# Edge-conditioned graph convolution followed by two relational graph convolutions

A Trainium2 kernel in Tile, and a series of changes to it. Each change is traced through the code, then its result is given.

A prologue builds edge tables, packs each edge's destination, type and source into integer keys in `srcI`, layer-normalises the first node chunks into DRAM segments as three BF parts, and computes a flag that chooses a fast or a general branch. In the fast branch `fast_l0` walks the edges in quads through `stage_a`, `stage_b` and `stage_c`: TensorE transposes edge attributes and runs the matmuls, ScalarE evaluates the exponential and logarithm of the softplus, and VectorE completes it and builds one-hot, duplicate and index tiles. A key-ordered list `todo` interleaves the remaining node chunks and the preparation of layer 1, including the DRAM copy `pkd` of the keys and gathers from it through `flat`. `node_stage` sums the four DRAM accumulators `acc_d`, normalises, and stores `h1d` and `x1d`, after which the relational layers work on SBUF accumulators such as `acc1`. Tile derives all semaphores from the tracked tile accesses, and rotating slots in each pool bound how far stages overlap.

## The inputs

The reference program's inputs, by name, type and shape:

~~~text
x: float32 [12500, 128]
src: int32 [212500]
dst: int32 [212500]
edge_attr_128: float32 [212500, 128]
edge_type_8: int32 [212500]
L0_gnn_W1: float32 [128, 128]
L0_gnn_b1: float32 [128]
L0_gnn_W2: float32 [128, 128]
L0_gnn_b2: float32 [128]
L1_gnn_basis1: float32 [4, 128, 128]
L1_gnn_comp1: float32 [8, 4]
L1_gnn_root1: float32 [128, 128]
L1_gnn_bias1: float32 [128]
L1_gnn_basis2: float32 [4, 128, 128]
L1_gnn_comp2: float32 [8, 4]
L1_gnn_root2: float32 [128, 128]
L1_gnn_bias2: float32 [128]
~~~

## The kernel

This version passes the check below. Parts that the changes do not touch are left out, as marked.

~~~python
from bisect import insort
from contextlib import ExitStack
import concourse.bass as bass
import concourse.tile as tile
from concourse import mybir
from concourse.masks import make_identity
from concourse._compat import with_exitstack
F32 = mybir.dt.float32
BF = mybir.dt.bfloat16
I32 = mybir.dt.int32
I16 = mybir.dt.int16
AF = mybir.ActivationFunctionType
OP = mybir.AluOpType
ET = mybir.EngineType
PSUM = bass.MemoryType.PSUM
DRAM = bass.MemoryType.DRAM
P = 128
R = 8
NBASIS = 4
WIN = 16
EPS = 1e-5
BIG = 1.0e6
@with_exitstack
def gnn_kernel(ctx: ExitStack, tc: tile.TileContext, x, src, dst, ea, et, W1, b1, W2, b2,
               basis1, comp1, root1, bias1, basis2, comp2, root2, bias2, out):
    nc = tc.nc
    N, F = x.shape
    E = src.shape[0]
    assert F == P
    NB = -(-N // P)
    NPAD = NB * P
    NROW = NPAD + P
    T = -(-E // P)
    NFULL = E // P
    REM = E - NFULL * P
    CH = -(-T // P)
    TP = CH * P
    G = -(-T // 8)
    NACC = 4
    NKEY = -(-8 * (N + 1) // P) * P
# ... lines 41 to 44 left out
    NQ = -(-NB * P // 8)
    CQ = -(-NQ // P)
    PKR = TP + 4
    RUN = 400
    LRUN = 392
    WROW = 288
    const = ctx.enter_context(tc.tile_pool(name="const", bufs=1))
    dram = ctx.enter_context(tc.tile_pool(name="dram", bufs=1, space=DRAM))
    ident = const.tile([P, P], F32, name="ident")
    nc.scalar.preload_act_table_set("natural_log_exp_and_others")
    make_identity(nc, ident)
    iota = const.tile([P, P], F32, name="iota")
    nc.gpsimd.iota(iota, pattern=[[1, P]], base=0, channel_multiplier=0, allow_small_or_imprecise_dtypes=True)
    pcol = const.tile([P, 1], F32, name="pcol")
    nc.gpsimd.iota(pcol, pattern=[[0, 1]], base=0, channel_multiplier=1, allow_small_or_imprecise_dtypes=True)
    tri = const.tile([P, P], F32, name="tri")
    nc.vector.tensor_scalar(tri, iota, pcol, None, op0=OP.is_le)
    zero = const.tile([P, 1024], F32, name="zero")
    acc_d = [dram.tile([NROW, P], F32, name=f"acc{k}") for k in range(NACC)]
# ... lines 64 to 69 left out
    srcT = const.tile([P, TP], F32, name="srcT")
    srcI = const.tile([P, TP], I32, name="srcI")
    dstT = const.tile([P, TP], F32, name="dstT")
    typT = const.tile([P, TP], F32, name="typT")
    wtab = srcT
    ftab = const.tile([P, max(TP + 8, 1024)], F32, name="ftab")
    basI = const.tile([1, C2 * P], I32, name="basI")
    sd16 = dram.tile([TP, 2, P], I16, name="sd16")
    pkd = dram.tile([PKR + 1, P], I32, name="pkd")
    krd = dram.tile([C2 * P, RUN], BF, name="krd")
    loopd = dram.tile([2, CQ * P * 8], F32, name="loopd")
    h0p = dram.tile([NROW, 3 * P], BF, name="h0p")
    h1d = dram.tile([NROW, P], F32, name="h1d")
    gd = dram.tile([NROW, P], F32, name="gd")
    x1d = dram.tile([NPAD, P], F32, name="x1d")
    W1s = const.tile([P, P], F32, name="W1s")
    W2s = const.tile([P, P], F32, name="W2s")
    root1s = const.tile([P, P], F32, name="root1s")
    root2s = const.tile([P, P], F32, name="root2s")
    Wr1 = const.tile([P, R, P], F32, name="Wr1")
    Wr2 = const.tile([P, R, P], F32, name="Wr2")
    cols = const.tile([P, 4], F32, name="cols")
    b2p = const.tile([3, 4, P], BF, name="b2p")
    ones3 = const.tile([3, P], BF, name="ones3")
    flagI = const.tile([1, 1], I32, name="flagI")
    bs1 = const.tile([P, NBASIS, P], F32, name="bs1")
    bs2 = const.tile([P, NBASIS, P], F32, name="bs2")
    coef1 = const.tile([P, NBASIS, NB], F32, name="coef1")
    coef2 = const.tile([P, NBASIS, NB], F32, name="coef2")
    nc.gpsimd.memset(coef1, 0.0)
    nc.gpsimd.memset(coef2, 0.0)
    tq = const.tile([P, max(CH, C2, CQ)], F32, name="tq")
    for c in range(max(CH, C2, CQ)):
        nc.gpsimd.tensor_scalar(tq[:, c:c + 1], pcol, float(P * c), None, op0=OP.add)
    def col(v):
        return v.rearrange("(p o) -> p o", o=1)
    def ln_stats(pool, xt, nb, mv, bs=None):
        st = pool.tile([P, 4, 6], F32, name="lnst")
        for b in bs or range(nb):
            nc.vector.bn_stats(st[:, b, :], xt[:, b, :])
            nc.vector.bn_aggr(mv[:, b, :], st[:, b, :])
    def ln_root(mv, sd):
        nc.vector.tensor_scalar(sd, mv[:, :, 1], EPS, None, op0=OP.add)
        nc.scalar.activation(sd, sd, AF.Ln)
        nc.scalar.activation(sd, sd, AF.Exp, scale=-0.5)
    def ln_inverse(mv, sd, rs):
        nc.vector.tensor_copy(rs[:, :, 0], sd)
        nc.vector.scalar_tensor_tensor(rs[:, :, 1], mv[:, :, 0], -1.0, sd, op0=OP.mult, op1=OP.mult)
    def ln_scales(pool, mv, rs, n):
        sd = pool.tile([P, n], F32, name="lnsd")
        ln_root(mv, sd)
        ln_inverse(mv, sd, rs)
    def layernorm_stats(pool, xt, nb):
        mv = pool.tile([P, nb, 2], F32, name="lnmv")
        rs = pool.tile([P, nb, 2], F32, name="lnrs")
# ... lines 125 to 129 left out
    def load_index(pool, name, a, eng):
        t = pool.tile([P, CH, P], I32, name="tm_" + name, bufs=1)
# ... lines 132 to 137 left out
        if REM:
            lr = pool.tile([1, P], I32, name="lr_" + name, bufs=1)
# ... lines 140 to 143 left out
    def load_dst(pool, eng):
        t = pool.tile([P, CH, WROW], I32, name="tm_dst", bufs=1)
# ... lines 146 to 158 left out
    def index_table(pool, pps, t, tab, copy):
        f = pool.tile([P, CH, P], F32, name="tmf", bufs=1)
        nc.vector.tensor_copy(f, t)
        for c0 in range(0, CH, 4):
            n = min(4, CH - c0)
            ps = pps.tile([P, 512], F32, name="pt")
            for c in range(n):
                nc.tensor.transpose(ps[:, c * P:(c + 1) * P], f[:, c0 + c, :], ident)
            copy(tab[:, c0 * P:(c0 + n) * P], ps[:, :n * P])
    eye = [nc.sync, nc.scalar]
    LAG = 128
    SEGG = 13
    GN = [8 * P * g * N // E for g in range(G + 1)]
    segs = []
    for g0 in range(0, G, SEGG):
# ... lines 174 to 176 left out
        segs.append((g0, g1, lo, hi, dram.tile([hi - lo, 3 * P], BF, name=f"h0s{g0}")))
    NCK = -(-NB // 4)
    RS = -(-512 * E // (N * P))
    RO = -(-LAG * E // (N * P))
    ready = [RS * (c + 1) + RO for c in range(NCK)]
    NRD = sum(r < T for r in ready)
    NSEG = len(segs)
# ... lines 184 to 195 left out
    def h0_steps(pool, xt, rs, c, stores, eng):
# ... lines 197 to 199 left out
        def norm():
            h = pool.tile([P, 4, P], F32, name="h")
            hp = pool.tile([P, 4, 3, P], BF, name="hp")
# ... lines 203 to 206 left out
        def rest():
            st["hr"] = hr = pool.tile([P, 4, P], F32, name="hr")
            nc.vector.tensor_sub(hr[:, :nb, :], st["h"][:, :nb, :], st["hp"][:, :nb, 0, :])
        def second():
            nc.scalar.copy(st["hp"][:, :nb, 1, :], st["hr"][:, :nb, :])
# ... lines 212 to 218 left out
    def h0_parts(*a):
        for f in h0_steps(*a):
            f()
    def seg_stores(b0, nb):
        return [(d, b0 * P - lo) for _, _, lo, hi, d in segs if lo <= b0 * P and (b0 + nb) * P <= hi]
    NHEAD = -(-min(segs[0][3], NPAD) // 512)
    mnrow = (typT, dstT)
    ready2 = [r - 4 * (c + 1) for c, r in enumerate(ready)]
    with tc.tile_pool(name="pro", bufs=1) as pro, tc.tile_pool(name="props", bufs=2, space=PSUM) as pps:
# ... lines 228 to 232 left out
        xh = pro.tile([P, NHEAD, 4, P], F32, name="xh")
# ... lines 234 to 238 left out
        b2r = pro.tile([3, P], F32, name="b2r")
        nc.gpsimd.dma_start(b2r, b2.rearrange("(o f) -> o f", o=1).to_broadcast([3, P]))
        lv = pro.tile([P, 2 * NSEG + NRD], F32, name="lv")
# ... lines 242 to 244 left out
        sel0 = pro.tile([P, P], F32, name="sel0")
        nc.vector.memset(sel0, 0.0)
        nc.vector.memset(sel0[0:1, :], 1.0)
        cnts = pro.tile([P, 16], F32, name="cnts")
        nc.vector.memset(cnts, 0.0)
        ones = pro.tile([P, 1], F32, name="ones")
# ... lines 251 to 253 left out
        psb = pps.tile([P, 512], F32, name="pt")
        nc.tensor.matmul(psb[:3, :P], cols[:, 0:1].to_broadcast([P, 3]), W2s, start=True, stop=True)
        nc.vector.tensor_add(b2r, b2r, psb[:3, :P])
        hi = pro.tile([3, 3, P], BF, name="b2hi")
        rem = pro.tile([3, 2, P], F32, name="b2rem")
# ... lines 259 to 263 left out
        sel = pro.tile([3, 2, P], F32, name="b2sel")
# ... lines 265 to 274 left out
        for c0 in range(0, T, 512):
            n = min(512, T - c0)
            ps = pps.tile([P, 512], F32, name="pt")
            nc.tensor.matmul(ps[:, :n], sel0, dstT[:, c0:c0 + n], start=True, stop=True)
            nc.scalar.copy(ftab[:, c0:c0 + n], ps[:, :n])
        scr = pro.tile([P, TP], F32, name="scr")
# ... lines 281 to 292 left out
        hi2 = pro.tile([P, CH, 2], I32, name="hi2")
# ... lines 294 to 298 left out
        own = pro.tile([P, CH, P], F32, name="own")
        nlast = pro.tile([P, CH, P], F32, name="nlast")
# ... lines 301 to 314 left out
        psf = pps.tile([P, 512], F32, name="pt")
        nc.tensor.matmul(psf[:1, :16], ones, cnts, start=True, stop=True)
        fl = pro.tile([1, 2], F32, name="fl")
        nc.vector.tensor_reduce(fl[:, 0:1], psf[:1, :15], axis=mybir.AxisListType.X, op=OP.add)
        nc.vector.tensor_scalar(fl[:, 0:1], fl[:, 0:1], float(sum(seen)), None, op0=OP.is_equal)
        nc.vector.scalar_tensor_tensor(flagI, psf[:1, 15:16], float(N), fl[:, 0:1], op0=OP.is_equal, op1=OP.mult)
        assert len(seen) < 16
        r16 = pro.tile([P, CH, 2, P], I16, name="r16")
# ... lines 323 to 325 left out
        mvh = pro.tile([P, NHEAD * 4, 2], F32, name="mvh")
        rsh = pro.tile([P, NHEAD * 4, 2], F32, name="rsh")
# ... lines 328 to 331 left out
        for c in range(NHEAD):
            h0_parts(pro, xh[:, c], rsh[:, 4 * c:4 * c + 4], c, seg_stores, nc.sync)
        index_table(pro, pps, ts_, srcT, nc.scalar.copy)
        nc.vector.tensor_scalar(cols[:, 3:4], cols[:, 0:1], -1.0, None, op0=OP.mult)
        kI = srcI.rearrange("p (c e) -> p c e", e=P)
        nc.vector.scalar_tensor_tensor(kI, td, 8.0, ty, op0=OP.mult, op1=OP.add)
        nc.vector.tensor_scalar(kI, kI, 14, None, op0=OP.logical_shift_left)
        nc.vector.tensor_tensor(kI, kI, ts_, op=OP.bitwise_or)
        edge = pro.tile([P, 2, P], I32, name="edge")
        nc.gpsimd.memset(edge[:, 0, :], 0x7fffffff)
        nc.gpsimd.memset(edge[:, 1, :], ((8 * N) << 14) | NPAD)
        nc.sync.dma_start(pkd[0:1, :], edge[0:1, 0, :])
        nc.sync.dma_start(pkd[TP + 1:, :], edge[:PKR - TP, 1, :])
        fmI = pro.tile([P, CH], I32, name="fmI")
        fm = pro.tile([P, CH], F32, name="fm")
        i0 = pro.tile([P, CH], F32, name="i0")
        nc.vector.tensor_scalar(fmI, td[:, :, 0], -P, None, op0=OP.bitwise_and)
        nc.vector.tensor_scalar(fm, fmI, 1.0, None, op0=OP.add)
        nc.vector.tensor_add(nlast, nlast, td)
        for c in range(CH):
            nc.vector.scalar_tensor_tensor(scr[:, :P], nlast[:, c, :], fm[:, c:c + 1], iota, op0=OP.subtract,
                                           op1=OP.is_ge, accum_out=i0[:, c:c + 1])
        mn = pro.tile([P, 2, CH], F32, name="mn")
        nc.vector.scalar_tensor_tensor(mn[:, 0, :], fmI, -1.0 / P, tq[:, :CH], op0=OP.mult, op1=OP.add)
        nc.vector.tensor_tensor(mn[:, 1, :], fmI, i0, op=OP.add)
        nc.vector.scalar_tensor_tensor(mn[:, 1, :], i0, float(P), mn[:, 1, :], op0=OP.is_lt, op1=OP.mult)
        for s in range(2):
            for c0 in range(0, CH, 4):
                n = min(4, CH - c0)
                ps = pps.tile([P, 512], F32, name="pt")
                for c in range(n):
                    nc.tensor.matmul(ps[:, c * P:(c + 1) * P], mn[:, s, c0 + c:c0 + c + 1].to_broadcast([P, P]), ident,
                                     start=True, stop=True)
                nc.scalar.copy(mnrow[s][:, c0 * P:(c0 + n) * P], ps[:, :n * P])
        for d in (h1d, gd):
            nc.sync.dma_start(d[NPAD:NROW, :], zero[:, :P])
    def h0_chunk(pool, c, stores):
        xt = pool.tile([P, 4, P], F32, name="xt")
        nb = h0_load(xt, c)
        h0_parts(pool, xt, layernorm_stats(pool, xt, nb), c, stores, nc.sync)
# ... lines 372 to 380 left out
    def mix_weights(pool, basis, comp, Wr, bs):
        nc.sync.dma_start(bs, basis.rearrange("b i o -> i b o"))
        cb = pool.tile([P, R * NBASIS], F32, name="cb")
        cbs.append(cb)
        nc.sync.dma_start(cb, comp.rearrange("(o r) b -> o (r b)", o=1).to_broadcast([P, R * NBASIS]))
        def one(r, ks=range(NBASIS)):
            for k in ks:
                j = r * NBASIS + k
                if k == 0:
                    nc.vector.tensor_scalar(Wr[:, r, :], bs[:, 0, :], cb[:, j:j + 1], None, op0=OP.mult)
                else:
                    nc.vector.scalar_tensor_tensor(Wr[:, r, :], bs[:, k, :], cb[:, j:j + 1], Wr[:, r, :],
                                                   op0=OP.mult, op1=OP.add)
        return one
    def node_stage(acc, x1):
        with tc.tile_pool(name="nd", bufs=3) as nd:
            scales = {}
            def stats(i):
                nb = min(4, NB - 4 * i)
                o, w = 4 * i * P, nb * P
                nc.gpsimd.memset(acc[:, o:o + w], 0.0)
                tl = []
                for k in range(NACC):
                    t = nd.tile([P, 4, P], F32, name=f"a{k}")
                    nc.sync.dma_start(t[:, :nb, :], acc_d[k][o:o + w, :].rearrange("(b p) f -> p b f", p=P))
                    tl.append(t)
                xs = x1[:, o:o + w].rearrange("p (b f) -> p b f", f=P)
                nc.gpsimd.tensor_add(tl[0][:, :nb, :], tl[0][:, :nb, :], tl[1][:, :nb, :])
                nc.vector.tensor_add(tl[2][:, :nb, :], tl[2][:, :nb, :], tl[3][:, :nb, :])
                nc.vector.tensor_add(xs, tl[0][:, :nb, :], tl[2][:, :nb, :])
                mv = nd.tile([P, nb, 2], F32, name="n_mv")
                sd = nd.tile([P, nb], F32, name="n_sd")
                ln_stats(nd, xs, nb, mv)
                ln_root(mv, sd)
                scales[i] = (xs, mv, sd)
            def norm(i):
                nb = min(4, NB - 4 * i)
                o, w = 4 * i * P, nb * P
                xs, mv, sd = scales.pop(i)
                rs = nd.tile([P, nb, 2], F32, name="n_rs")
                ln_inverse(mv, sd, rs)
                h = nd.tile([P, 4, P], F32, name="h1")
                for b in range(nb):
                    nc.scalar.activation(h[:, b, :], xs[:, b, :], AF.Relu, bias=rs[:, b, 1:2], scale=rs[:, b, 0:1])
                return nc.scalar.dma_start(h1d[o:o + w, :].rearrange("(b p) f -> p b f", p=P), h[:, :nb, :])
            for i in range(NCK + 1):
                if i < NCK:
                    stats(i)
                if i >= 1:
                    last = norm(i - 1)
            with tc.issue_after(last.ins):
                for b0 in range(0, NB, 8):
                    nb = min(8, NB - b0)
                    nc.scalar.dma_start(x1d[b0 * P:(b0 + nb) * P, :].rearrange("(b p) f -> p b f", p=P),
                                      x1[:, b0 * P:(b0 + nb) * P].rearrange("p (b f) -> p b f", f=P))
    def loop_sum(pool, pps, h, coef, bs, pr, b0, n):
        w = n * P
        for b in range(NBASIS):
# ... lines 439 to 441 left out
            pt = pps.tile([P, 512], F32, name="mt")
# ... lines 443 to 447 left out
    def own_block(acc, loops, pool, pps, b0, n):
        o, w = b0 * P, n * P
        h = pool.tile([P, 4, P], F32, name="oh1", bufs=1)
        nc.sync.dma_start(h[:, :n, :], h1d[o:o + w, :].rearrange("(b p) f -> p b f", p=P))
        pt = pps.tile([P, 512], F32, name="mt")
        for b in range(n):
            nc.tensor.transpose(pt[:, b * P:(b + 1) * P], h[:, b, :], ident)
        hT = zero[:, 0:512] if loops else pool.tile([P, 512], F32, name="hT")
        nc.scalar.copy(hT[:, :w], pt[:, :w])
        pr = pps.tile([P, 512], F32, name="ml")
# ... lines 458 to 461 left out
    def mid_block(acc, acc2, loops, pool, pps, b0, n):
        o, w = b0 * P, n * P
        g = pool.tile([P, 512], F32, name="mg")
        nc.scalar.activation(g[:, :w], acc[:, o:o + w], AF.Relu, bias=cols[:, 1:2])
        pt = pps.tile([P, 512], F32, name="mt")
        for b in range(n):
            nc.tensor.transpose(pt[:, b * P:(b + 1) * P], g[:, b * P:(b + 1) * P], ident)
        gn = pool.tile([P, 4, P], F32, name="mgn")
        nc.scalar.copy(gn.rearrange("p b f -> p (b f)")[:, :w], pt[:, :w])
        nc.sync.dma_start(gd[o:o + w, :].rearrange("(b p) f -> p b f", p=P), gn[:, :n, :])
        def init():
            pr = pps.tile([P, 512], F32, name="ml")
# ... lines 474 to 478 left out
    def mid_stage(acc, acc2):
        with tc.tile_pool(name="ms", bufs=2) as ms, tc.tile_pool(name="msps", bufs=2, space=PSUM) as mps:
# ... lines 481 to 483 left out
    def fin_block(acc, pool, pps, b0, n):
        o, w = b0 * P, n * P
        pt = pps.tile([P, 512], F32, name="mt")
        for b in range(n):
            nc.tensor.transpose(pt[:, b * P:(b + 1) * P], acc[:, o + b * P:o + (b + 1) * P], ident)
        xx = pool.tile([P, 512], F32, name="mg")
        nc.sync.dma_start(xx[:, :w].rearrange("p (b f) -> p b f", f=P),
                          x1d[o:o + w, :].rearrange("(b p) f -> p b f", p=P))
        ot = pool.tile([P, 4, P], F32, name="mgn").rearrange("p b f -> p (b f)")
# ... lines 493 to 500 left out
    def fin_stage(acc):
        with tc.tile_pool(name="fs", bufs=3) as fs, tc.tile_pool(name="fsps", bufs=2, space=PSUM) as fps:
            for b0 in range(0, NB, 4):
                fin_block(acc, fs, fps, b0, min(4, NB - b0))
    def fast_l0():
        with tc.tile_pool(name="f0", bufs=2) as f0, tc.tile_pool(name="f0ps", bufs=2, space=PSUM) as fps:
            fp = f0.tile([P, G], F32, name="fp", bufs=1)
            nc.vector.tensor_scalar(fp, ftab[:, 0:8 * G].rearrange("p (g k) -> p g k", k=8)[:, :, 0], pcol, None,
                                    op0=OP.add)
            dmy = f0.tile([P, T], F32, name="dmy", bufs=1)
            nc.vector.tensor_scalar(dmy, srcT[:, :T], -1.0, float(NPAD), op0=OP.mult, op1=OP.add)
            nc.vector.tensor_scalar(dmy, dmy, pcol, None, op0=OP.add)
            bseg = f0.tile([1, G], I32, name="bseg", bufs=1)
# ... lines 514 to 523 left out
            def load(g):
                t0 = 8 * g
                n = min(8, T - t0)
                nf = min(n, NFULL - t0)
                if g % SEGG == 0:
                    m = min(SEGG, G - g)
                    _, vals = nc.values_load_multi_w_load_instructions(
                        bseg[0:1, g:g + m], engines=[ET.SP], min_val=0, max_val=segs[g // SEGG][3] - segs[g // SEGG][2] - P,
                        skip_runtime_bounds_check_because="checked by the flag")
                    regs.update({g + i: v for i, v in enumerate(vals)})
                a = f0.tile([P, 8, P], F32, name="ea", bufs=3)
                if nf < n:
                    nc.vector.memset(a[:, nf, :], 0.0)
                if nf:
                    nc.sync.dma_start(a[:, :nf, :], ea[t0 * P:(t0 + nf) * P, :].rearrange("(k p) f -> p k f", p=P))
                if nf < n:
                    nc.sync.dma_start(a[:REM, nf, :], ea[NFULL * P:E, :])
                rows = f0.tile([P, 8, 2, P], I16, name="rows", bufs=3)
                nc.sync.dma_start(rows[:, :n].rearrange("p k s e -> p (k s e)"),
                                  sd16[t0:t0 + n].rearrange("(o k) s e -> o (k s e)", o=1).to_broadcast([P, n * 2 * P]))
                hw = f0.tile([P, 3, P], BF, name="hw", bufs=3)
                lo, hi, hd = segs[g // SEGG][2:]
                nc.sync.dma_start(hw.rearrange("p s f -> p (s f)"), hd[bass.ds(regs[g], P), :])
                grp[g] = (a, rows, hw)
            ust, mst = {}, {}
            anchor = []
            def stage_a(i):
                g, q0, n = quads[i]
                if g not in grp:
                    if g == 2:
                        with tc.issue_after(anchor[0].ins):
                            load(g)
                    else:
                        load(g)
                a, rows, hw = grp[g]
                k0 = q0 % 8
                w = n * P
                pt = fps.tile([P, 512], F32, name="pt", bufs=2)
                for k in range(n):
                    nc.tensor.transpose(pt[:, k * P:(k + 1) * P], a[:, k0 + k, :], ident)
                aT = f0.tile([P, 512], F32, name="aT")
                nc.scalar.copy(aT[:, :w], pt[:, :w])
                pz = fps.tile([P, 512], F32, name="pz", bufs=2)
                nc.tensor.matmul(pz[:, :w], W1s, aT[:, :w], start=True, stop=True)
                ex = f0.tile([P, 512], F32, name="ex")
                nc.scalar.activation(ex[:, :w], pz[:, :w], AF.Abs, bias=cols[:, 0:1])
                nc.scalar.activation(ex[:, :w], ex[:, :w], AF.Exp, scale=-1.0)
                nc.scalar.activation(ex[:, :w], ex[:, :w], AF.Ln, bias=0.5, scale=0.5)
                u = f0.tile([P, 512], F32, name="u")
                anchor[:] = [nc.vector.scalar_tensor_tensor(u[:, :w], pz[:, :w], cols[:, 3:4], ex[:, :w], op0=OP.max,
                                                            op1=OP.add)]
                oh = f0.tile([P, 4, P], BF, name="oh")
                nc.vector.tensor_scalar(oh[:, :n, :], rows[:, k0:k0 + n, 1, :], fp[:, g:g + 1], None, op0=OP.is_equal)
                eq = f0.tile([P, 4, P], F32, name="eq", bufs=3)
                cnt = f0.tile([P, 4], F32, name="cnt", bufs=3)
                for k in range(n):
                    nc.vector.scalar_tensor_tensor(eq[:, k, :], rows[:, k0 + k, 0, :], srcT[:, q0 + k:q0 + k + 1], tri,
                                                   op0=OP.is_equal, op1=OP.mult, accum_out=cnt[:, k:k + 1])
                idf = f0.tile([P, 4], F32, name="idf", bufs=3)
                nc.vector.scalar_tensor_tensor(idf[:, :n], cnt[:, :n], 1.0, dmy[:, q0:q0 + n], op0=OP.is_gt,
                                               op1=OP.mult)
                idx = f0.tile([P, 4], I32, name="idx", bufs=12)
                nc.vector.tensor_add(idx[:, :n], idf[:, :n], srcT[:, q0:q0 + n])
                ust[i] = (u, oh, eq, idx)
            def stage_b(i):
                g, q0, n = quads[i]
                hw = grp[g][2]
                u, oh, eq, idx = ust[i]
                w = n * P
                px = fps.tile([P, 4, P], F32, name="px", bufs=1)
                for k in range(n):
                    for s in range(3):
                        nc.tensor.matmul(px[:, k, :], oh[:, k, :], hw[:, s, :], start=s == 0, stop=s == 2)
                hx = f0.tile([P, 4, P], F32, name="hx")
                nc.scalar.copy(hx[:, :n, :], px[:, :n, :])
                pe = fps.tile([P, 4, P], F32, name="pe", bufs=2)
                nc.tensor.matmul(pe[:, :n, :], ones3, b2p[:, :n, :], start=True, stop=False, skip_group_check=True)
                for k in range(n):
                    nc.tensor.matmul(pe[:, k, :], u[:, k * P:(k + 1) * P], W2s, start=False, stop=k == n - 1,
                                     skip_group_check=True)
                m = f0.tile([P, 4, P], F32, name="m")
                nc.vector.tensor_mul(m[:, :n, :], pe[:, :n, :], hx[:, :n, :])
                mst[i] = m
            def stage_c(i):
# ... lines 608 to 610 left out
                pd = fps.tile([P, 4, P], F32, name="pd", bufs=1)
                for k in range(n):
                    nc.tensor.matmul(pd[:, k, :], eq[:, k, :], m[:, k, :], start=True, stop=True)
                s = f0.tile([P, 4, P], F32, name="s", bufs=4)
# ... lines 615 to 619 left out
            zrow = f0.tile([P, 3 * P], BF, name="zrow", bufs=1)
# ... lines 621 to 625 left out
            mv = f0.tile([P, NCK * 4, 2], F32, name="mv", bufs=1)
            rs = f0.tile([P, NCK * 4, 2], F32, name="rs", bufs=1)
            def h_load(c, c0):
                if c == c0:
                    t = f0.tile([P, 4, 4, P], F32, name="xa", bufs=3)
                    xg.update({c0 + k: t[:, k] for k in range(4)})
                h0_load(xg[c], c)
            def h_stats(c, b0):
                nb = min(4, NB - 4 * c)
                if b0 < nb:
                    ln_stats(f0, xg[c], nb, mv[:, 4 * c:4 * c + 4], range(b0, min(nb, b0 + 2)))
            def h_scales(c0, c1):
                n = min(NB, 4 * c1) - 4 * c0
                m, s = mv[:, 4 * c0:4 * c0 + n], rs[:, 4 * c0:4 * c0 + n]
                sd = f0.tile([P, n], F32, name="lnsd", bufs=2)
                return [lambda: nc.vector.tensor_scalar(sd, m[:, :, 1], EPS, None, op0=OP.add),
                        lambda: (nc.scalar.activation(sd, sd, AF.Ln), nc.scalar.activation(sd, sd, AF.Exp, scale=-0.5)),
                        lambda: ln_inverse(m, sd, s)]
            todo = []
            def later(at, fs):
                fs[0]()
                for k, f in enumerate(fs[1:]):
                    insort(todo, (at + 1 + k, f), key=lambda v: v[0])
            due = {}
            for c in range(NHEAD, NCK):
                due[c] = 2 * min([g0 for g0, g1, lo, hi, _ in segs if lo < 512 * (c + 1) and hi > 512 * c])
            when = {}
            for c in range(NCK - 1, NHEAD - 1, -1):
                when[c] = max(0, min(due[c] - 14, when.get(c + 1, due[c]) - 5))
            for c0 in range(NHEAD, NCK, 4):
                c1 = min(NCK, c0 + 4)
                root = max(2 * (c1 - c0) + 5, when[c0] - 4)
                for c in range(c0, c1):
                    st = max(3 + c - c0, root - 3 * (c1 - c))
                    todo.append((max(1, st - 5), lambda c=c, c0=c0: h_load(c, c0)))
                    todo += [(st + k, lambda c=c, k=k: h_stats(c, 2 * k)) for k in range(2)]
                    at = max(root + 2 + c - c0, when[c])
                    todo.append((at, lambda c=c, at=at: later(
                        at, h0_steps(f0, xg[c], rs[:, 4 * c:4 * c + 4], c, seg_stores, nc.sync))))
                todo.append((root - 1, lambda c0=c0, c1=c1, at=root - 1: later(at, h_scales(c0, c1))))
            flat = pkd.rearrange("r (e o) -> (r e) o", o=1)
            n0 = f0.tile([P, C2], F32, name="n0", bufs=1)
            n8 = f0.tile([P, C2], F32, name="n8", bufs=1)
            e0 = f0.tile([P, C2], I32, name="e0", bufs=1)
            tr = f0.tile([P, CQ], F32, name="tr", bufs=1)
            trI = f0.tile([P, CQ], I32, name="trI", bufs=1)
            q8 = f0.tile([P, CQ], F32, name="q8", bufs=1)
            q64 = f0.tile([P, CQ], F32, name="q64", bufs=1)
            j8 = f0.tile([P, 8], F32, name="j8", bufs=1)
            nc.vector.tensor_scalar(q8, tq[:, :CQ], 8.0, None, op0=OP.mult)
            nc.vector.tensor_scalar(q64, tq[:, :CQ], 64.0, None, op0=OP.mult)
            nc.vector.tensor_scalar(j8, iota[:, :8], 8.0, None, op0=OP.mult)
            def ip(shape, name, dt=I32, bufs=1):
                return f0.tile(shape, dt, name=name, bufs=bufs)
            def shift(o, a, n):
                nc.vector.tensor_scalar(o, a, n, None, op0=OP.logical_shift_right)
            def mask(o, a, n):
                nc.vector.tensor_scalar(o, a, n, None, op0=OP.bitwise_and)
            spans = [(8 * g0, TP if g1 == G else 8 * g1, lo, hi) for g0, g1, lo, hi, _ in segs]
            def find(c):
                near = [s for s in spans if s[0] - (s[3] - 1) // P < P * (c + 1) and s[1] - 1 - s[2] // P >= P * c]
                a, z = min(s[0] for s in near), max(s[1] for s in near)
                o = ip([P, TP], "fnd", BF)
                nc.vector.scalar_tensor_tensor(o[:, :z - a], mnrow[0][:, a:z], tq[:, c:c + 1], mnrow[1][:, a:z],
                                               op0=OP.is_equal, op1=OP.mult, accum_out=n0[:, c:c + 1])
                nc.vector.scalar_tensor_tensor(e0[:, c:c + 1], tq[:, c:c + 1], float(P), n0[:, c:c + 1],
                                               op0=OP.mult, op1=OP.add)
                nc.vector.tensor_scalar(n8[:, c:c + 1], n0[:, c:c + 1], 8.0, None, op0=OP.mult)
            def find_loop(c):
                q0, q1 = 8 * P * c, 8 * P * (c + 1) - 8
                a = max([0] + [min(s[1], T) for s in spans if s[3] <= q0])
                z = min([T] + [s[0] for s in spans if s[2] >= q1])
                o = ip([P, TP], "fnd", BF)
                nc.vector.tensor_scalar(o[:, :z - a], ftab[:, a:z], q8[:, c:c + 1], 0.0, op0=OP.is_lt, op1=OP.add,
                                        accum_out=tr[:, c:c + 1])
                nc.vector.tensor_scalar(trI[:, c:c + 1], tr[:, c:c + 1], float(a), float(P), op0=OP.add, op1=OP.mult)
            def basis_row(c):
                ps = fps.tile([P, 512], F32, name="pt", bufs=2)
                nc.tensor.matmul(ps[0:1, :P], n0[:, c:c + 1], ident, start=True, stop=True)
                nc.scalar.copy(basI[:, c * P:(c + 1) * P], ps[0:1, :P])
            def pack_steps(c):
                st = {}
                W = 144
                def fetch():
                    st["g"] = g = ip([P, RUN], "pg", bufs=2)
                    nc.gpsimd.indirect_dma_start(out=g, out_offset=None, in_=flat,
                                                 in_offset=bass.IndirectOffsetOnAxis(ap=e0[:, c:c + 1], axis=0))
                def split():
                    st.update(k=ip([P, RUN], "pk"), x=ip([P, W], "px_"), s=ip([P, W], "ps_"), b=ip([P, W], "pb"))
                    shift(st["k"], st["g"], 14)
                def keys():
                    kr = ip([P, RUN], "pkr", BF)
                    nc.vector.tensor_scalar(kr, st["k"], n8[:, c:c + 1], None, op0=OP.subtract)
                    nc.sync.dma_start(krd[c * P:(c + 1) * P, :], kr)
                def same():
                    d = ip([P, W + 1], "pd_")
                    shift(d, st["g"][:, P:P + W + 1], 17)
                    nc.vector.tensor_tensor(st["b"], d[:, :W], d[:, 1:], op=OP.is_equal)
# ... lines 724 to 728 left out
                def drop():
                    x = st["x"]
                    nc.vector.scalar_tensor_tensor(x, x, 1.0, st["s"], op0=OP.add, op1=OP.add)
                    nc.vector.tensor_tensor(x, x, st["b"], op=OP.mult)
                def pick(k):
                    x, b = st["x"], st["b"]
                    nc.vector.tensor_scalar(b, x, 17 + k, 1, op0=OP.logical_shift_right, op1=OP.bitwise_and)
                    nc.vector.tensor_tensor(b, b, x, op=OP.mult)
# ... lines 737 to 755 left out
                def turn():
                    f3 = st["f3"]
                    ps = fps.tile([P, 512], F32, name="pt", bufs=2)
                    for k in range(3):
                        nc.tensor.transpose(ps[:, k * P:(k + 1) * P], f3[:, k, :], ident)
                    st["ps"] = ps
                def spread():
                    ps = st["ps"]
                    for k, tab in enumerate((srcI, dstT, typT)):
                        nc.scalar.copy(tab[:, c * P:(c + 1) * P], ps[:, k * P:(k + 1) * P])
# ... lines 766 to 769 left out
            def loop_steps(c):
                st = {}
                W = 3 * P
                def fetch():
                    st["g"] = g = ip([P, LRUN], "pg2", bufs=2)
                    nc.gpsimd.indirect_dma_start(out=g, out_offset=None, in_=flat,
                                                 in_offset=bass.IndirectOffsetOnAxis(ap=trI[:, c:c + 1], axis=0))
# ... lines 777 to 781 left out
                def keys():
                    nc.vector.tensor_scalar(st["kk"], st["k"], q64[:, c:c + 1], None, op0=OP.subtract)
                def nodes():
                    shift(st["d"], st["g"], 17)
                def lasts():
                    d = st["d"]
                    nc.vector.tensor_tensor(st["nl"], d[:, :W], d[:, 1:W + 1], op=OP.not_equal)
                def local():
                    nc.vector.tensor_scalar(st["jl"], st["d"][:, :W], q8[:, c:c + 1], 1.0, op0=OP.subtract, op1=OP.add)
                def own():
                    nc.vector.tensor_tensor(st["jl"], st["jl"], st["nl"], op=OP.mult)
                def find(j):
                    o = ip([P, W], "pco", BF)
                    nc.vector.scalar_tensor_tensor(o, st["jl"], float(j + 1), st["kk"][:, :W], op0=OP.is_equal,
                                                   op1=OP.mult, accum_out=st["lk"][:, j:j + 1])
                def count(j):
                    o = ip([P, W], "pco", BF)
                    nc.vector.tensor_scalar(o, st["kk"][:, :W], st["lk"][:, j:j + 1], 0.0, op0=OP.is_equal, op1=OP.add,
                                            accum_out=st["ct"][:, j:j + 1])
# ... lines 801 to 810 left out
            lcol = f0.tile([P, 2, P], F32, name="lcol", bufs=1)
            def loop_cols():
                o = f0.tile([P, 2, P], F32, name="lrow", bufs=1)
                nc.sync.dma_start(o[:NB], loopd[:, :NB * P].rearrange("s (b n) -> b s n", n=P))
                ps = fps.tile([P, 512], F32, name="pt", bufs=2)
                for s in range(2):
                    nc.tensor.transpose(ps[:, s * P:s * P + NB], o[:NB, s, :], ident[:NB, :NB])
                    nc.scalar.copy(lcol[:, s, :NB], ps[:, s * P:s * P + NB])
            lmask = f0.tile([P, NB], F32, name="lmask", bufs=1)
            def loop_coef(r, i, b0):
                if i == 0 and b0 == 0:
                    nc.vector.scalar_tensor_tensor(lmask, lcol[:, 0, :NB], float(r), lcol[:, 1, :NB], op0=OP.is_equal,
                                                   op1=OP.mult)
                cb, co = cbs[i], (coef1, coef2)[i]
                for b in range(b0, b0 + 2):
                    s = cb[:, r * NBASIS + b:r * NBASIS + b + 1]
                    if r == 0:
                        nc.vector.tensor_scalar(co[:, b, :], lmask, s, None, op0=OP.mult)
                    else:
                        nc.vector.scalar_tensor_tensor(co[:, b, :], lmask, s, co[:, b, :], op0=OP.mult, op1=OP.add)
            mix = {}
            todo.append((6, lambda: nc.sync.dma_start(pkd[1:TP + 1, :].rearrange("(c p) e -> p c e", p=P),
                                                      srcI.rearrange("p (c e) -> p c e", e=P))))
            steps = [(0.5, lambda c=c: find(c)) for c in range(C2)] + [(0.4, lambda c=c: find_loop(c)) for c in range(CQ)]
            for i, (basis, comp, Wr, bs) in enumerate(((basis1, comp1, Wr1, bs1), (basis2, comp2, Wr2, bs2))):
                steps.append((0.0, lambda i=i, basis=basis, comp=comp, Wr=Wr, bs=bs:
                              mix.update({i: mix_weights(f0, basis, comp, Wr, bs)})))
            steps += [(0.1, lambda c=c: basis_row(c)) for c in range(C2)]
            units = []
            for c in range(max(C2, CQ)):
                if c < CQ:
                    units.append(loop_steps(c))
                if c < C2:
                    units.append(pack_steps(c))
            steps.append((0.0, units[0][0]))
            for i in range(2):
                for r in range(R):
                    for k in range(0, NBASIS, 2):
                        steps.append((0.4, lambda i=i, r=r, k=k: mix[i](r, range(k, k + 2))))
            for i, (_, fs) in enumerate(units):
                if i + 1 < len(units):
                    steps.append((0.0, units[i + 1][0]))
                steps += fs
            steps += [(4.0, loop_cols)]
# ... lines 855 to 880 left out
    def fast_conv(f1, fps, acc, table, Wr, first, own, block):
# ... lines 882 to 884 left out
        H = 16
# ... lines 886 to 893 left out
        def gather(t):
            gt = f1.tile([P, P], F32, name="gt", bufs=19)
# ... lines 896 to 909 left out
        def counts(q):
# ... lines 911 to 913 left out
            kr = f1.tile([P, 4, RUN], BF, name="kr", bufs=2)
# ... lines 915 to 917 left out
            cnt = f1.tile([P, 4], F32, name="cnt", bufs=3)
            for k in range(n):
                sc = f1.tile([P, RUN], BF, name="sc")
# ... lines 921 to 935 left out
        for i, h0 in enumerate(starts):
            nh = (starts + [T2])[i + 1] - h0
            while more:
                more.pop(0)()
            if done < NCK and ready2[done] <= before and ready2[done] < T2:
                owns(done + 1)
# ... lines 942 to 945 left out
            pT = f1.tile([P, H, P], F32, name="pT")
            for q0 in range(h0, h0 + nh, 4):
# ... lines 948 to 950 left out
                pp = fps.tile([P, 4, P], F32, name="pp")
                for k in range(n):
                    t = q0 + k
                    S = f1.tile([P, P], F32, name="S", bufs=6)
                    nc.vector.scalar_tensor_tensor(S, iota, segl[:, t:t + 1], wtab[:, t:t + 1].to_broadcast([P, P]),
                                                   op0=OP.is_equal, op1=OP.mult)
                    nc.tensor.matmul(pp[:, k, :], gts.pop(t), S, start=True, stop=True)
                nc.scalar.copy(pT[:, q0 - h0:q0 - h0 + n, :], pp[:, :n, :])
                qi += 1
                counts(qi)
# ... lines 961 to 963 left out
            po = fps.tile([P, 512], F32, name="po")
# ... lines 965 to 977 left out
    def gen_edge(pool, i):
# ... lines 979 to 982 left out
        for name, tab in (("src", srcI), ("dst", dstT), ("typ", typT)):
            c = pool.tile([P, 1], F32, name="c_" + name)
# ... lines 985 to 987 left out
    def gen_row(pool, a, i, pad, name):
        r = pool.tile([P, P], I32, name="r_" + name)
# ... lines 990 to 1001 left out
    def dedupe(pool, row, c, base):
        eq = pool.tile([P, P], F32, name="g_eq")
        cnt = pool.tile([P, 1], F32, name="g_cnt")
        nc.vector.scalar_tensor_tensor(eq, row, c, tri, op0=OP.is_equal, op1=OP.mult, accum_out=cnt)
        d = pool.tile([P, 1], F32, name="g_d")
        nc.vector.tensor_scalar(d, pcol, float(base), c, op0=OP.add, op1=OP.subtract)
        nc.vector.scalar_tensor_tensor(d, cnt, 1.0, d, op0=OP.is_gt, op1=OP.mult)
        idx = pool.tile([P, 1], I32, name="g_idx")
        nc.vector.tensor_add(idx, d, c)
        return eq, idx
    def gen_tables():
        with tc.tile_pool(name="gt", bufs=1) as gt, tc.tile_pool(name="gtps", bufs=2, space=PSUM) as gps:
# ... lines 1014 to 1016 left out
            zrow = gt.tile([P, 3 * P], BF, name="zrow")
# ... lines 1018 to 1025 left out
    def gen_l0():
        with tc.tile_pool(name="g0", bufs=1) as g0, tc.tile_pool(name="g0ps", bufs=1, space=PSUM) as gps:
            def body(i):
                e = gen_edge(g0, i)
                n = e["n"]
                a = g0.tile([P, P], F32, name="g_a")
# ... lines 1032 to 1037 left out
                di = g0.tile([P, 1], I32, name="g_di")
                nc.vector.tensor_copy(di, e["dst"])
                hp = g0.tile([P, 3 * P], BF, name="g_hp")
                nc.gpsimd.indirect_dma_start(out=hp, out_offset=None, in_=h0p,
                                             in_offset=bass.IndirectOffsetOnAxis(ap=di, axis=0))
                hx = g0.tile([P, P], F32, name="g_hx")
                nc.vector.tensor_add(hx, hp[:, P:2 * P], hp[:, 2 * P:])
                nc.vector.tensor_add(hx, hx, hp[:, :P])
                pt = gps.tile([P, P], F32, name="g_pt")
                nc.tensor.transpose(pt, a, ident)
                aT = g0.tile([P, P], F32, name="g_aT")
                nc.scalar.copy(aT, pt)
                pz = gps.tile([P, P], F32, name="g_pz")
                nc.tensor.matmul(pz, W1s, aT, start=True, stop=True)
                ex = g0.tile([P, P], F32, name="g_ex")
# ... lines 1053 to 1055 left out
                u = g0.tile([P, P], F32, name="g_u")
                nc.vector.scalar_tensor_tensor(u, pz, cols[:, 3:4], ex, op0=OP.max, op1=OP.add)
                pe = gps.tile([P, P], F32, name="g_pe")
                nc.tensor.matmul(pe, ones3, b2p[:, 0, :], start=True, stop=False)
                nc.tensor.matmul(pe, u, W2s, start=False, stop=True)
                m = g0.tile([P, P], F32, name="g_m")
                nc.vector.tensor_mul(m, pe, hx)
                eq, idx = dedupe(g0, row, e["src"], NPAD)
                pd = gps.tile([P, P], F32, name="g_pd")
                nc.tensor.matmul(pd, eq, m, start=True, stop=True)
                s = g0.tile([P, P], F32, name="g_s")
# ... lines 1067 to 1070 left out
    def gen_counts():
        cntd = dram.tile([NKEY + P, 16], F32, name="cntd")
        clear(cntd, NKEY + P, 16, [nc.sync])
        with tc.tile_pool(name="gc", bufs=1) as gc:
            def key(i):
                e = gen_edge(gc, i)
                k = gc.tile([P, 1], F32, name="g_k")
                nc.vector.scalar_tensor_tensor(k, e["dst"], 8.0, e["typ"], op0=OP.mult, op1=OP.add)
                return k
            def count(i):
# ... lines 1081 to 1083 left out
                kr = gc.tile([P, P], F32, name="g_kr")
                nc.vector.scalar_tensor_tensor(kr, dr, 8.0, tr, op0=OP.mult, op1=OP.add)
                eq, idx = dedupe(gc, kr, k, NKEY)
                c = gc.tile([P, 1], F32, name="g_c")
                nc.vector.tensor_scalar(eq, kr, k, 0.0, op0=OP.is_equal, op1=OP.add, accum_out=c)
                c16 = gc.tile([P, 16], F32, name="g_c16")
# ... lines 1090 to 1092 left out
            def weight(i):
                k = key(i)
                ki = gc.tile([P, 1], I32, name="g_ki")
                nc.vector.tensor_copy(ki, k)
                c16 = gc.tile([P, 16], F32, name="g_g16")
                nc.gpsimd.indirect_dma_start(out=c16, out_offset=None, in_=cntd,
                                             in_offset=bass.IndirectOffsetOnAxis(ap=ki, axis=0))
                w = gc.tile([P, 1], F32, name="g_w")
# ... lines 1101 to 1105 left out
    def gen_conv(acc, table, Wr):
        sumd = acc_d[1]
        clear(sumd, NROW, P, [nc.sync])
        with tc.tile_pool(name="g1", bufs=1) as g1, tc.tile_pool(name="g1ps", bufs=1, space=PSUM) as gps:
            def body(i):
                e = gen_edge(g1, i)
                w = g1.tile([P, 1], F32, name="g_w")
                nc.vector.tensor_copy(w, wtab[:, bass.ds(i, 1)])
                row = gen_row(g1, dst, i, N, "dst")
                si = g1.tile([P, 1], I32, name="g_si")
                nc.vector.tensor_copy(si, e["src"])
                gt = g1.tile([P, P], F32, name="g_gt")
# ... lines 1118 to 1120 left out
                pt = gps.tile([P, P], F32, name="g_pt")
                nc.tensor.transpose(pt, gt, ident)
                gT = g1.tile([P, P], F32, name="g_gT")
                nc.scalar.copy(gT, pt)
                msk = g1.tile([P, R], F32, name="g_msk")
                nc.vector.tensor_scalar(msk, iota[:, :R], e["typ"], None, op0=OP.is_equal)
                m = g1.tile([P, P], F32, name="g_m")
                nc.vector.memset(m, 0.0)
                for hf in range(2):
                    pw = gps.tile([P, 4, P], F32, name=f"g_pw{hf}")
# ... lines 1131 to 1136 left out
                pd = gps.tile([P, P], F32, name="g_pd")
                nc.tensor.matmul(pd, eq, m, start=True, stop=True)
                s = g1.tile([P, P], F32, name="g_s")
# ... lines 1140 to 1143 left out
            for b in range(NB):
                a = g1.tile([P, P], F32, name="g_a")
                nc.sync.dma_start(a, sumd[b * P:(b + 1) * P, :])
                pt = gps.tile([P, P], F32, name="g_pt")
# ... lines 1148 to 1150 left out
    def acc_tile(pool, k):
        t = pool.tile([P, NPAD + WIN], F32, name=f"acc_s{k}")
        nc.vector.memset(t[:, NPAD:], 0.0)
        return t
    with tc.If(fv > 0) as cmp:
        clear_rest()
        fast_l0()
        with tc.tile_pool(name="accp", bufs=1) as accp:
            acc1 = acc_tile(accp, 1)
            with tc.tile_pool(name="x1p", bufs=1) as x1p:
                node_stage(acc1, x1p.tile([P, NPAD], F32, name="x1"))
            with tc.tile_pool(name="accp2", bufs=1) as accp2, tc.tile_pool(name="f1", bufs=2) as f1, \
                    tc.tile_pool(name="f1ps", bufs=2, space=PSUM) as fps:
# ... lines 1164 to 1167 left out
    with cmp.Else():
# ... lines 1169 to 1171 left out
        with tc.tile_pool(name="accq", bufs=1) as accq:
            acc1 = acc_tile(accq, 1)
            with tc.tile_pool(name="x1q", bufs=1) as x1q:
                node_stage(acc1, x1q.tile([P, NPAD], F32, name="x1"))
            with tc.tile_pool(name="accq2", bufs=1) as accq2:
# ... lines 1177 to 1182 left out
_INS = ['x', 'src', 'dst', 'edge_attr_128', 'edge_type_8', 'L0_gnn_W1', 'L0_gnn_b1', 'L0_gnn_W2', 'L0_gnn_b2',
        'L1_gnn_basis1', 'L1_gnn_comp1', 'L1_gnn_root1', 'L1_gnn_bias1', 'L1_gnn_basis2', 'L1_gnn_comp2',
        'L1_gnn_root2', 'L1_gnn_bias2']
def kernel(**inputs):
# ... lines 1187 to 1191 left out
    for name in _INS:
        a = _np.ascontiguousarray(inputs[name])
        arrays[f"in_{name}_dram"] = a
        args.append(nc.dram_tensor(f"in_{name}_dram", a.shape, mybir.dt.from_np(a.dtype), kind="ExternalInput").ap())
    o = nc.dram_tensor("out_0_dram", tuple(inputs['x'].shape), F32, kind="ExternalOutput").ap()
# ... lines 1197 to 1201 left out
~~~

## The check

Each version is built for the chip and then run in the instruction-level simulator with its race detector on. The run must end, and the outputs must be finite and agree with the reference within bounds. A version can fail by a data race (a PSUM bank conflict among them), a semaphore race, a deadlock, NaN or inf, wrong values, a read of memory that it has not written, or a refusal by the build. The simulator fills memory that was never written with NaN and refuses most reads of bytes that still belong to an earlier tile. Tile gives a tile its slot at its first write; tiles of one tag take their slots in the order in which the code first writes them, while other ready work may be reordered; a deadlock over slots is found when the kernel is built.

## Change 1, to the kernel above

~~~diff
--- before.py
+++ after.py
@@ -393,12 +393,26 @@
                                                    op0=OP.mult, op1=OP.add)
         return one
     def node_stage(acc, x1):
-        with tc.tile_pool(name="nd", bufs=3) as nd:
-            scales = {}
+        with tc.tile_pool(name="nd", bufs=3) as nd, tc.tile_pool(name="ndps", bufs=2, space=PSUM) as nps:
+            scales, hs, hts = {}, {}, {}
+            def turn(i):
+                nb = min(4, NB - 4 * i)
+                h = hs.pop(i)
+                pt = nps.tile([P, 512], F32, name="ndt")
+                for b in range(nb):
+                    nc.tensor.transpose(pt[:, b * P:(b + 1) * P], h[:, b, :], ident)
+                hT = nd.tile([P, 512], F32, name="hT")
+                nc.scalar.copy(hT[:, :nb * P], pt[:, :nb * P])
+                hts[i] = hT
+            def root(i):
+                o = 4 * i * P
+                w = min(4, NB - 4 * i) * P
+                pr = nps.tile([P, 512], F32, name="ndr")
+                nc.tensor.matmul(pr[:, :w], root1s, hts.pop(i)[:, :w], start=True, stop=True)
+                nc.scalar.activation(acc[:, o:o + w], pr[:, :w], AF.Identity, bias=cols[:, 1:2])
             def stats(i):
                 nb = min(4, NB - 4 * i)
                 o, w = 4 * i * P, nb * P
-                nc.gpsimd.memset(acc[:, o:o + w], 0.0)
                 tl = []
                 for k in range(NACC):
                     t = nd.tile([P, 4, P], F32, name=f"a{k}")
~~~

The change opens a PSUM pool `nps` in `node_stage`, defines `turn` and `root`, which transpose `h` and write `acc` through `root1s`, and drops the memset of `acc`. Two things are to be checked: whether every column of `acc` below `NPAD` is written before its first read, and whether `nps` fits in PSUM beside the pools open at both calls of `node_stage`.

`acc_tile` writes only `t[:, NPAD:]`, the last `WIN` = 16 columns. The dropped memset in `stats` was what `node_stage` wrote below `NPAD`. After the diff the one write of `acc` left in `node_stage` is the activation inside `root`. The loop that drives the stage calls `stats(i)` and `norm(i - 1)` and nothing else. `hs` and `hts` start empty, and `norm` still keeps its `h` local. So `turn` and `root` never run, and `node_stage` returns with every column below `NPAD` unwritten.

In the fast branch `accp` opens after `fast_l0` has closed `f0`, so `acc1` lies on bytes that `f0`'s tiles held, of which `fp` is the first that the code writes. Layer 1 takes `acc` as input, as `mid_block` does with `acc[:, o:o + w]`. Its read of these columns meets an earlier tile's bytes.

`nps` asks for two tags of two slots, four of eight banks. `f0ps` is closed and `f1ps` not yet open at the fast call, and `accq` and `x1q` around the other call are SBUF pools. PSUM is not the fault.

Verdict: it reads memory that it has not written, or goes out of bounds.

Result: the version read memory that it had not written, or went out of bounds.

~~~text
RuntimeError: Attempt to read data for sbuf tensor acc_s1_33192 (id: 5883) accessed memory that's potentially conflicting with
  - fp_556 (line 521, id: 70)
~~~

## Change 2, to the kernel above

~~~diff
--- before.py
+++ after.py
@@ -550,11 +550,7 @@
             def stage_a(i):
                 g, q0, n = quads[i]
                 if g not in grp:
-                    if g == 2:
-                        with tc.issue_after(anchor[0].ins):
-                            load(g)
-                    else:
-                        load(g)
+                    load(g)
                 a, rows, hw = grp[g]
                 k0 = q0 % 8
                 w = n * P
@@ -582,7 +578,7 @@
                 idf = f0.tile([P, 4], F32, name="idf", bufs=3)
                 nc.vector.scalar_tensor_tensor(idf[:, :n], cnt[:, :n], 1.0, dmy[:, q0:q0 + n], op0=OP.is_gt,
                                                op1=OP.mult)
-                idx = f0.tile([P, 4], I32, name="idx", bufs=12)
+                idx = f0.tile([P, 4], I32, name="idx", bufs=4)
                 nc.vector.tensor_add(idx[:, :n], idf[:, :n], srcT[:, q0:q0 + n])
                 ust[i] = (u, oh, eq, idx)
             def stage_b(i):
~~~

The change issues `load(g)` for group 2 without `tc.issue_after` and cuts the buffers of `idx` from 12 to 4. Two things are to be checked: whether group 2's loads need no order behind `anchor[0]` beyond their tracked dependencies, and whether no `idx` slot's release depends on an instruction that itself waits behind the tile needing that slot.

`anchor[0]` is a vector instruction, and `issue_after` holds back only what the block traces on that engine. `load(2)` issues its transfers with `nc.sync.dma_start`; its only vector work is the memset of a padding slice when `nf < n`. `ea`, `rows` and `hw` have `bufs=3`, so groups 0, 1 and 2 each find an empty slot. With `SEGG = 13`, `load(0)` filled `regs[2]`, and the prologue's `NHEAD` loop stored the chunks that make up `segs[0]`. Tracked dependencies cover every input of group 2.

Quad i+4 takes the `idx` slot of quad i. Its `idx` needs `idf`, hence `cnt`, hence its own `eq`. `eq` has three slots, so that write waits for the `pd` matmuls of quad i+1. `pd` has one slot, so those matmuls wait until quad i's `pd` has been read out.

By then quad i is past its matmuls. Its `idx` travels in `ust[i]` for its own quad, whose remaining work takes nothing from quad i+4. The release never stands behind the request, and four slots form no circle.

Verdict: it passes the check.

Result: the version passed the check.

## Change 3, to the kernel above

~~~diff
--- before.py
+++ after.py
@@ -829,7 +829,7 @@
                     else:
                         nc.vector.scalar_tensor_tensor(co[:, b, :], lmask, s, co[:, b, :], op0=OP.mult, op1=OP.add)
             mix = {}
-            todo.append((6, lambda: nc.sync.dma_start(pkd[1:TP + 1, :].rearrange("(c p) e -> p c e", p=P),
+            todo.append((1, lambda: nc.sync.dma_start(pkd[1:TP + 1, :].rearrange("(c p) e -> p c e", p=P),
                                                       srcI.rearrange("p (c e) -> p c e", e=P))))
             steps = [(0.5, lambda c=c: find(c)) for c in range(C2)] + [(0.4, lambda c=c: find_loop(c)) for c in range(CQ)]
             for i, (basis, comp, Wr, bs) in enumerate(((basis1, comp1, Wr1, bs1), (basis2, comp2, Wr2, bs2))):
~~~

The change lowers the `todo` key of the DMA that copies `srcI` into `pkd[1:TP + 1, :]` from 6 to 1. Two things are to be checked: whether `srcI` holds its finished keys when the DMA reads it and keeps them until `spread` may overwrite it, and whether every gather through `flat` is ordered after the DMA's write of `pkd`.

The keys are finished in the prologue: three vector instructions write `kI`, which is a view of all of `srcI`, before `fast_l0` is called. The copy in `todo` is traced after them at key 1 as at key 6, so Tile makes it wait for the last of the three. The view is [P, CH, P] on both sides, since `TP = CH * P`. `spread` overwrites `srcI` with values that `turn` made from gathered rows; moving the copy forward in a list kept in key order cannot put it behind any `spread`. The printed `todo` entries that it may pass, `h_load` and `h_stats`, work on `xa` and `mv`.

The gathers read `flat`, a view of the same DRAM tile `pkd`. The unmodified kernel traces them behind the copy at key 6, and a smaller key leaves them behind it. The Trainium skill's page "DMA: Bandwidth & Descriptors" says a DMA that reads another's output must wait for its completion semaphore. Tile emits that wait from the tracked write of `pkd`, so each gather sees the landed keys.

Verdict: it passes the check.

Result: the version passed the check.

## Change 4, to the kernel above

~~~diff
--- before.py
+++ after.py
@@ -333,10 +333,11 @@
             h0_parts(pro, xh[:, c], rsh[:, 4 * c:4 * c + 4], c, seg_stores, nc.sync)
         index_table(pro, pps, ts_, srcT, nc.scalar.copy)
         nc.vector.tensor_scalar(cols[:, 3:4], cols[:, 0:1], -1.0, None, op0=OP.mult)
-        kI = srcI.rearrange("p (c e) -> p c e", e=P)
+        kI = pro.tile([P, CH, P], I32, name="kI")
         nc.vector.scalar_tensor_tensor(kI, td, 8.0, ty, op0=OP.mult, op1=OP.add)
         nc.vector.tensor_scalar(kI, kI, 14, None, op0=OP.logical_shift_left)
         nc.vector.tensor_tensor(kI, kI, ts_, op=OP.bitwise_or)
+        nc.sync.dma_start(pkd[1:TP + 1, :].rearrange("(c p) e -> p c e", p=P), kI)
         edge = pro.tile([P, 2, P], I32, name="edge")
         nc.gpsimd.memset(edge[:, 0, :], 0x7fffffff)
         nc.gpsimd.memset(edge[:, 1, :], ((8 * N) << 14) | NPAD)
~~~

The change builds the packed keys in a new tile `kI` of pool `pro` instead of a view of `srcI`, and adds a DMA from `kI` into `pkd[1:TP + 1, :]`. Two things are to be checked: whether pool `pro` has SBUF room for `kI` beside its other tiles, and whether every DMA that fills `pkd[1:TP + 1, :]` reads written keys.

The new tile is [P, CH, P] of I32, CH × 512 bytes a partition, the same as `own` or `nlast` in that pool. Its three vector writers and the new DMA are ordered as a plain write-then-read on one tile, so rows 1 to `TP` of `pkd` receive finished keys in the prologue. This place does not decide the outcome.

Two DMAs now fill `pkd[1:TP + 1, :]`. The entry with key 6 in `todo` is untouched, and its source is `srcI.rearrange("p (c e) -> p c e", e=P)`, the whole of `srcI`. Until the diff, `kI` was a view of that tile, so the key arithmetic was what wrote it. Now the arithmetic lands in `pro`. The other printed writer in the fast branch is `spread`, and it copies what `turn` made out of rows gathered from `flat`, behind this copy.

When the entry runs, `srcI` has never been written, and the simulator refuses the read. A chip would be harmed too: this later copy would replace the good keys in `pkd` with stale bytes before the gathers.

Verdict: it reads memory that it has not written, or goes out of bounds.

Result: the version read memory that it had not written, or went out of bounds.

~~~text
RuntimeError: Attempt to read data for sbuf tensor srcI_78 (id: 12) accessed memory that's uninitialized
~~~

## Change 5, to the kernel above

~~~diff
--- before.py
+++ after.py
@@ -654,10 +654,10 @@
                 when[c] = max(0, min(due[c] - 14, when.get(c + 1, due[c]) - 5))
             for c0 in range(NHEAD, NCK, 4):
                 c1 = min(NCK, c0 + 4)
-                root = max(2 * (c1 - c0) + 5, when[c0] - 4)
+                root = max(2 * (c1 - c0) + 2, when[c0] - 4)
                 for c in range(c0, c1):
-                    st = max(3 + c - c0, root - 3 * (c1 - c))
-                    todo.append((max(1, st - 5), lambda c=c, c0=c0: h_load(c, c0)))
+                    st = max(c - c0, root - 3 * (c1 - c))
+                    todo.append((max(0, st - 5), lambda c=c, c0=c0: h_load(c, c0)))
                     todo += [(st + k, lambda c=c, k=k: h_stats(c, 2 * k)) for k in range(2)]
                     at = max(root + 2 + c - c0, when[c])
                     todo.append((at, lambda c=c, at=at: later(
@@ -829,8 +829,6 @@
                     else:
                         nc.vector.scalar_tensor_tensor(co[:, b, :], lmask, s, co[:, b, :], op0=OP.mult, op1=OP.add)
             mix = {}
-            todo.append((6, lambda: nc.sync.dma_start(pkd[1:TP + 1, :].rearrange("(c p) e -> p c e", p=P),
-                                                      srcI.rearrange("p (c e) -> p c e", e=P))))
             steps = [(0.5, lambda c=c: find(c)) for c in range(C2)] + [(0.4, lambda c=c: find_loop(c)) for c in range(CQ)]
             for i, (basis, comp, Wr, bs) in enumerate(((basis1, comp1, Wr1, bs1), (basis2, comp2, Wr2, bs2))):
                 steps.append((0.0, lambda i=i, basis=basis, comp=comp, Wr=Wr, bs=bs:
~~~

The change lowers the bounds that place `h_load`, `h_stats` and `h_scales` in `todo`, and removes the `todo` entry that copies `srcI` into `pkd`. Two things are to be checked: whether each chunk's load, statistics and scales are still written in that order, and whether `pkd[1:TP + 1, :]` holds the packed keys before the `fetch` functions gather through `flat`.

With four chunks and `root` at its floor of 10, `st` becomes 0, 1, 4 and 7. Loads take keys 0, 0, 0 and 2, and the last `h_stats` takes key 8. `h_scales` starts at `root - 1` = 9 and its other parts take 10 and 11, while the first `h0_steps` entry takes at least 12. Each load is appended ahead of its own statistics where keys tie. Load, statistics, scales and normalisation keep their order.

The prologue writes `pkd[0:1, :]` and `pkd[TP + 1:, :]` from `edge`. Rows 1 to `TP` were filled by the removed entry. The keys are still computed into `srcI`, but nothing now carries them to `pkd`.

`steps.append((0.0, units[0][0]))` still issues the gather of the first unit, a `loop_steps` one, through `flat`. Each partition takes `LRUN = 392` consecutive elements, more than three rows of 128. A run that starts in row 0 crosses into row 1 after at most 128 elements, and one that starts in rows 1 to `TP` is there at once. The gather reads DRAM that was never written.

Verdict: it reads memory that it has not written, or goes out of bounds.

Result: the version read memory that it had not written, or went out of bounds.

~~~text
RuntimeError: Attempt to read data for DRAM tensor pkd_84 accessed memory that's partially uninitialized
~~~
